# A change to a kernel

A Trainium2 kernel in raw Bass. Each change is traced through the code before it is run; then its result is given, and at the end why.

## The inputs

From the reference program:

~~~python
kernel_name = 'mk_gnn_resnorm_d1_gnn_r32_bd027d'
_drawn_inputs = setup_inputs
def setup_inputs(seed: int=0):
    np.random.seed(seed)
    _w = jnp.asarray
    def _rec_inputs():
        import jax
        import jax.numpy as jnp
        _gk = jax.random.key(seed)
        x = -0.000202 + 1 * jax.random.normal(jax.random.fold_in(_gk, 1), (50000, 128), jnp.float32)
        _s = jax.random.randint(jax.random.fold_in(_gk, 2), (12500,), 0, 50000, jnp.int32)
        _d = jax.random.randint(jax.random.fold_in(_gk, 3), (12500,), 0, 50000, jnp.int32)
        _loop = jnp.arange(50000, dtype=jnp.int32)
        src = jnp.concatenate([_s, _d, _loop])
        dst = jnp.concatenate([_d, _s, _loop])
        _o = jnp.argsort(dst, stable=True)
        src = src[_o]
        dst = dst[_o]
        return (x, src, dst)
    x, src, dst = _rec_inputs()
    def _L0_gnn_setup():
        import jax, jax.numpy as jnp
        import numpy as np
        NUM_LAYERS = 4
        HIDDEN = 128
        N_NODES = 50000
        N_EDGES = 25000
        def _gru_cell(inp, h, w_ih, w_hh, b_ih, b_hh):
            gi = inp @ w_ih.T + b_ih
            gh = h @ w_hh.T + b_hh
            i_r, i_z, i_n = jnp.split(gi, 3, axis=-1)
            h_r, h_z, h_n = jnp.split(gh, 3, axis=-1)
            r = jax.nn.sigmoid(i_r + h_r)
            z = jax.nn.sigmoid(i_z + h_z)
            n = jnp.tanh(i_n + r * h_n)
            return (1.0 - z) * n + z * h
        key = jax.random.key(seed)
        ks = jax.random.split(key, 8)
        s = 1.0 / np.sqrt(HIDDEN)
        node_embed = jax.random.normal(ks[0], (N_NODES, HIDDEN), dtype=jnp.float32)
        edge_index = jax.random.randint(ks[1], (2, N_EDGES), 0, N_NODES, dtype=jnp.int64)
        weight = jax.random.normal(ks[2], (NUM_LAYERS, HIDDEN, HIDDEN), dtype=jnp.float32) * s
        w_ih = jax.random.normal(ks[3], (3 * HIDDEN, HIDDEN), dtype=jnp.float32) * s
        w_hh = jax.random.normal(ks[4], (3 * HIDDEN, HIDDEN), dtype=jnp.float32) * s
        b_ih = jax.random.normal(ks[5], (3 * HIDDEN,), dtype=jnp.float32) * s
        b_hh = jax.random.normal(ks[6], (3 * HIDDEN,), dtype=jnp.float32) * s
        return {'node_embed': node_embed, 'edge_index': edge_index, 'weight': weight, 'w_ih': w_ih, 'w_hh': w_hh, 'b_ih': b_ih, 'b_hh': b_hh}
    _L0_gnn_all = _L0_gnn_setup()
    _L0_gnn_in = {k: v for k, v in _L0_gnn_all.items() if k in ('weight', 'w_ih', 'w_hh', 'b_ih', 'b_hh')}
    del _L0_gnn_all
    return {'x': x, 'src': src, 'dst': dst, 'L0_gnn_weight': _L0_gnn_in['weight'], 'L0_gnn_w_ih': _L0_gnn_in['w_ih'], 'L0_gnn_w_hh': _L0_gnn_in['w_hh'], 'L0_gnn_b_ih': _L0_gnn_in['b_ih'], 'L0_gnn_b_hh': _L0_gnn_in['b_hh']}
def setup_inputs(seed=0):
    import zlib
    import numpy as np
    out = dict(_drawn_inputs(seed))
    spreads = {}
    factors = {}
    for name, (base, spread) in spreads.items():
        noise = np.random.default_rng([zlib.crc32(name.encode()), seed]).standard_normal(out[name].shape)
        drawn = base * np.exp(spread * noise) if base else spread * noise
        out[name] = jnp.asarray(drawn.astype(out[name].dtype))
    for name, factor in factors.items():
        out[name] = (out[name] * factor).astype(out[name].dtype)
    return out
~~~

## The kernel

This version passes the check below. Parts that the changes do not touch are left out, as marked.

~~~python
from contextlib import ExitStack
import concourse.bass as bass
from concourse import mybir
F32 = mybir.dt.float32
F32R = mybir.dt.float32r
I32 = mybir.dt.int32
U8 = mybir.dt.uint8
ALU = mybir.AluOpType
ACT = mybir.ActivationFunctionType
P = 128
BANK = 512
D = 128
ROWS = 125
SIXTEENTHS = 112
RPP = 4
BLK = ROWS * RPP
CP = ROWS
COLS = RPP * CP
SP = ROWS + 1
HPITCH = COLS + 2
PARTS = (slice(0, SIXTEENTHS), slice(SIXTEENTHS, ROWS))
SPANS = ((0, 42), (42, 84), (84, SP))
TILES = len(SPANS)
WIDTHS = tuple(RPP * (min(hi, ROWS) - lo) for lo, hi in SPANS)
FROM = tuple(RPP * lo for lo, hi in SPANS)
SELW = RPP * SP
CAP = TILES * P
HALF = COLS // 2
RING = 5
UNROLL = 10
# ... lines 31 to 36 left out
ROUNDS = 15
SLOTS = 8 * ROUNDS
def live(r):
    return max(0, 160 - 28 * r), WIN - 19 * r
EPS = 1e-5
ROWLAG = 2
# ... lines 43 to 49 stand in the diff
V_WEIGHTS = V_BIAS + 1
V_KEYS = V_WEIGHTS + 6 + 2
V_SRC = V_KEYS + 2 * ROUNDS - 1 + 4
V_SLOTS = V_SRC + 1
V_CHECKS = V_SLOTS + 6
V_IDX = V_CHECKS + 1
V_TABLES = V_IDX + 1
V_FLAG = V_TABLES + 1
def build(nc, x, src, dst, weight, w_ih, w_hh, b_ih, b_hh, out):
    N = x.shape[0]
    E = src.shape[0]
    L = weight.shape[0]
    NB = N // BLK
    GROUPS = NB // UNROLL
# ... lines 64 to 67 left out
    assert NB * BLK == N and GROUPS * UNROLL == NB and EP * EC == E and NCH * CHUNK == E and NB <= P and EP <= P
# ... lines 69 to 71 left out
    columns = [None] + [nc.dram_tensor(f"columns_{l}", [NB, P, COLS], F32, kind="Internal").ap() for l in range(1, L)]
    def rows_of(t, b):
        v = t.rearrange("(b p k) f -> b p (k f)", p=ROWS, k=RPP)
# ... lines 75 to 78 left out
    with ctx:
# ... lines 80 to 88 left out
        node_of_col = sb("node_of_col", [P, SELW])
# ... lines 90 to 98 left out
        bsum = sb("bsum", [P, 3])
# ... lines 100 to 110 left out
        sel8_mem = sb("sel8", [P, max(NB * SELW, 4 * words[0])], U8)
        sel8 = sel8_mem[:, 0:NB * SELW].rearrange("p (b c) -> p b c", c=SELW)
# ... lines 113 to 137 left out
        before = sb("before", [CHUNK, CHUNK])
# ... lines 139 to 149 left out
        zeros = early(RPP * D)[0:ROWS, :]
# ... lines 151 to 153 left out
        sel = sb("sel", [P, 2, SELW], F32R)
        hT = sb("hT", [P, RING, COLS])
        h_hi = sb("h_hi", [P, RING * HPITCH], F32R)
        h_lo = sb("h_lo", [P, RING * HPITCH], F32R)
        aggT = sb("aggT", [P, COLS])
        a_hi = sb("a_hi", [P, RING, COLS], F32R)
        a_lo = sb("a_lo", [P, RING, COLS], F32R)
        rg = sb("rg", [P, COLS])
        zg = sb("zg", [P, COLS])
        narg = sb("narg", [P, COLS])
        diff = sb("diff", [P, COLS])
        newT = sb("newT", [P, RING, COLS])
        o_rows = sb("o_rows", [ROWS, RING, RPP * D])
        x_rows = sb("x_rows", [ROWS, RING, RPP * D])
        y_rows = sb("y_rows", [ROWS, UNROLL, RPP * D])
        new_flat = newT[:, :, :].rearrange("p r n -> p (r n)")
        y_flat = y_rows[:, :, :].rearrange("p r n -> p (r n)")
# ... lines 171 to 175 left out
        bn = sb("bn", [ROWS, UNROLL, RPP, 6])
        mv = sb("mv", [ROWS, UNROLL, RPP, 4])
        veps = sb("veps", [ROWS, UNROLL, RPP])
        rstd = sb("rstd", [ROWS, UNROLL, RPP])
        nmr = sb("nmr", [ROWS, UNROLL, RPP])
        mhalf = sb("mhalf", [ROWS, RING, RPP])
        pH = ps("pH", BANK)
        pA = ps("pA", 2 * BANK)
        pR = ps("pR", BANK)
        pZ = ps("pZ", BANK)
# ... lines 186 to 188 left out
        def spaced(bank):
            return bank[:, 0:RPP * SP].rearrange("p (k r) -> p k r", k=RPP)
        sums_of = spaced(pA)[:, :, 0:ROWS]
# ... lines 192 to 194 left out
        def n_bank(u):
            return (pIN[:, 0:COLS], pA[:, BANK:BANK + COLS])[u % 2]
        def part_of(parts, u):
            at = u % RING * HPITCH
            return parts[:, at:at + COLS]
        def spread(parts, u):
            whole = parts[:, :]
            return bass.AP(whole.tensor, u % RING * HPITCH, [whole.ap[0], [ROWS, RPP], [1, SP]])
        def by_rows(cols):
            return cols.rearrange("p (k r) -> p k r", k=RPP)
        def of_rows(cols, j):
            return by_rows(cols)[:, :, SPANS[j][0]:min(SPANS[j][1], ROWS)]
        def sums_of_tile(bank, j):
            return spaced(bank)[:, :, SPANS[j][0]:SPANS[j][1]]
        def sums_of_rows(bank, j):
            return spaced(bank)[:, :, SPANS[j][0]:min(SPANS[j][1], ROWS)]
        def first_bank(j):
            return (pA, pA[:, BANK:2 * BANK], pIN)[j]
# ... lines 213 to 262 left out
        s_z = sem("z_gate")
# ... lines 264 to 267 left out
        s_e = sem("z_times_difference")
# ... lines 269 to 280 left out
        s_clear = sem("sums_cleared")
# ... lines 282 to 292 left out
        def blocks(eng, step):
            for u in range(UNROLL):
                step(0, u, u == 0, False)
            with eng.Fori(1, GROUPS - 1) as i:
                for u in range(UNROLL):
                    step(i, u, False, False)
            for u in range(UNROLL):
                step(GROUPS - 1, u, False, u == UNROLL - 1)
        def after(i, u, k=1):
            i, u = i + (u + k) // UNROLL, (u + k) % UNROLL
            return UNROLL * i + u, u, i
        def on_from(l, i, u, k):
            if exists(i, u, k):
                b, v, j = after(i, u, k)
                return l, b, v, j
            if l < L - 1:
                return l + 1, (u + k) % UNROLL, (u + k) % UNROLL, 0
            return None
# ... lines 311 to 314 left out
        def turn(i, u):
            return UNROLL // RING * i + u // RING
        def half_done(i, u, at):
            if u % RING != at % RING:
                return None
            first = u - at
# ... lines 321 to 324 left out
        def exists(i, u, k):
            return not isinstance(i, int) or UNROLL * i + u + k < NB
# ... lines 327 to 333 left out
        def _(sp):
# ... lines 335 to 365 left out
            def fast_path():
                for l in range(L):
# ... lines 368 to 409 left out
                    else:
                        for k in range(OUTLAG, 0, -1):
                            if k <= RING:
                                sp.wait_ge(s_olast, RING - k + 1)
                            store(l, NB - k, UNROLL - k, True)
# ... lines 415 to 417 left out
            def general_path():
                sp.wait_ge(s_pH, PRE)
                for u in range(RING):
                    sp.wait_ge(s_xld[u], 32)
                for l in range(L):
# ... lines 423 to 427 left out
                    def edge_row(r, first):
                        if not (first and l == 0):
# ... lines 430 to 438 left out
                    def one(b, first):
                        if not (first and l == 0):
# ... lines 441 to 446 left out
                        sp.dma_start(y_rows[:, 1, :], rows_of(edge_sum, b)).then_inc(s_agld, 16)
# ... lines 448 to 457 left out
        def _(pool):
# ... lines 459 to 461 left out
            nc.gpsimd.iota(node_of_col[:, :], [[1, RPP], [RPP, SP]], base=0, channel_multiplier=0,
# ... lines 463 to 476 left out
            for parts in (h_hi, h_lo):
                pads = parts[:, :].bitcast(F32).rearrange("p (r c) -> p r c", c=HPITCH)[:, :, COLS:HPITCH]
# ... lines 479 to 491 left out
            for l, whole in enumerate((rg, zg, narg, diff)):
# ... lines 493 to 496 left out
            def split_h(l, b, u, behind=None, whole=False, ready=1):
                cols = slice(0, COLS if whole or l == L - 1 else HALF)
                pool.wait_ge(s_hhi, l * NB + b + ready)
                if behind is not None:
                    pool.wait_ge(s_e, behind)
# ... lines 502 to 507 left out
            def gather(l, b, u, t, used):
# ... lines 509 to 511 left out
                if isinstance(b, int) and b < RING and l == 0:
# ... lines 513 to 516 left out
                for j in range(TILES):
                    pool.indirect_dma_start(
                        out=gath[:, u % RING, j, :], out_offset=None, in_=states[l],
                        in_offset=bass.IndirectOffsetOnAxis(ap=idx[:, u % RING, j:j + 1], axis=0),
                        bounds_check=last_node, oob_is_err=False).then_inc(
                            s_gath0[j] if isinstance(b, int) and b == 0 else s_gath[u % RING], 16)
            for c in range(PRE):
# ... lines 524 to 526 left out
            def fast_path():
                for l in range(L):
                    def step(i, u, first, last):
                        b = UNROLL * i + u
                        if first and l:
# ... lines 532 to 535 left out
                        coming = on_from(l, i, u, PRE)
                        if coming:
                            split_h(*coming[:3], l * NB + b if exists_before(i, u, 1) else None)
# ... lines 539 to 541 left out
                        if exists(i, u, RING):
                            gather(l, b + RING, u, turn(i, u) + 1, True)
                    blocks(pool, step)
                    if l == L - 1:
                        root(slice(RING, UNROLL - LATE), TURNS - 1)
                        root(slice(UNROLL - LATE, UNROLL), TURNS)
            def general_path():
                for l in range(L):
                    def edge_row(r, first):
# ... lines 551 to 565 left out
                    def one(b, first):
                        split_h(l, b, 0, None, True, PRE + 1)
# ... lines 568 to 577 left out
        def _(pe):
            pe.wait_ge(s_const, 7)
            pe.wait_ge(s_v, V_ONEHOT)
            for j in range(TILES):
                last = nc.tensor.matmul(pA[0:NB, j * (MF + 1):(j + 1) * (MF + 1)], onehot[0:EP, j * NB:(j + 1) * NB],
# ... lines 583 to 593 left out
            for l, bank in enumerate((pZ, pHN, pIN, pH)):
                nc.tensor.matmul(bank[:, 0:3 * D], wT[:, l, :], wihT[:, :], start=True, stop=True).then_inc(s_wf, 1)
            def at_least(s, value, start):
                if not start:
                    pe.wait_ge(s, value)
            def turn_h(g, u, loaded, loads, start):
                pe.wait_ge(loaded, 16 * loads)
                at_least(s_hhi, g, start)
                for k in range(RPP):
                    last = nc.tensor.transpose(pH[:, k * CP:k * CP + ROWS], x_rows[:, u % RING, k * D:(k + 1) * D],
                                               ident[0:ROWS, 0:ROWS])
# ... lines 605 to 607 left out
            for c in range(PRE):
                turn_h(c, c, s_xld[c % RING], 2, c == 0)
            pe.wait_ge(s_v, V_SRC)
            for j in range(TILES):
                last = nc.tensor.transpose(pA[:, BANK + j * NB:BANK + (j + 1) * NB],
# ... lines 613 to 615 left out
            for j in range(TILES):
                last = nc.tensor.transpose(pA[:, j * NB:(j + 1) * NB], slot_dl[0:NB, j * P:(j + 1) * P], ident[0:NB, 0:NB])
# ... lines 618 to 622 left out
            def sum_edges(l, b, u, start):
                g = l * NB + b
                at_least(s_alo if l == L - 1 else s_agg, g, start)
                passes = []
                if l == L - 1:
                    pe.wait_ge(s_hlo, g + 1)
                    passes += [(spaced(pA), ident_r[:, :], spread(part, u), begins) for part, begins in ((h_hi, True), (h_lo, False))]
                passes += [(sums_of_tile(pA, j), part[:, u % 2, j, :], selection(u, j), begins)
                           for j in range(TILES) for part, begins in ((g_hi, l < L - 1), (g_lo, False))]
                pe.wait_ge(s_sel, g + 1)
                pe.wait_ge(s_ghi, g + 1)
                pe.wait_ge(s_glo, g + 1)
                for k, (to, rows, cols, begins) in enumerate(passes):
                    ends = k == len(passes) - 1 if l == L - 1 else not begins
                    last = nc.tensor.matmul(to, rows, cols, start=begins, stop=ends)
                last.then_inc(s_pA, 1)
# ... lines 639 to 649 left out
            def r_on_state(l, b, u, start, halves, ready=1):
                g = l * NB + b
                pe.wait_ge(s_hlo, g + ready)
                if halves:
                    pe.wait_ge(s_hlov, g + 1 - PRE)
                at_least(s_r, g, start)
                product(l, u, pR[:, 0:COLS], 0, ("state",), True, False)
            def hn_on_state(l, b, u, start):
                at_least(s_t1, l * NB + b, start)
                product(l, u, pHN[:, 0:COLS], 2, ("state",)).then_inc(s_HN, 1)
            def sum_first(l, start):
                at_least(s_alo if l == L - 1 else s_agg, l * NB, start)
# ... lines 662 to 672 left out
                                     stop=True).then_inc(s_pA if ends(j) else s_pA0, 1)
            def r_on_sums(l, b, u):
                pe.wait_ge(s_alo, l * NB + b + 1)
                product(l, u, pR[:, 0:COLS], 0, ("in",), False, True).then_inc(s_R, 1)
            def n_on_sums(l, b, u, reused):
                if reused is not None:
# ... lines 679 to 688 stand in the diff
            def turn_back(l, b, u, start, added=None):
                g = l * NB + b
                pe.wait_ge(s_new, g + 1)
                if l == L - 1:
                    if start:
                        pe.wait_ge(s_o, l * NB)
                    elif added is not None:
                        pe.wait_ge(s_y, added)
                else:
                    at_least(s_o, g, start and l == 0)
                bank = bank_of_rows(l, u)
                for k in range(RPP):
                    last = nc.tensor.transpose(bank[0:ROWS, k * D:(k + 1) * D], newT[:, u % RING, k * CP:k * CP + ROWS],
                                               ident[:, :])
                last.then_inc(s_pO, 1)
            def fast_path():
                for l in range(L):
                    def step(i, u, first, last):
                        b = UNROLL * i + u
                        start = first and l == 0
                        ramp = isinstance(i, int) and i == 0 and u < RAMP
                        r_on_state(l, b, u, start, l < L - 1 and (l > 0 or exists_before(i, u, PRE)))
                        if not start:
                            hn_on_state(l, b, u, start)
                        if first:
                            sum_first(l, start)
                        if first and l:
                            z_on_state(l, 0, 0, start)
# ... lines 717 to 738 stand in the diff
                                      pb - 1 if exists_before(i, u, 3) else None)
                        if l == 0 and exists(i, u, 4):
                            nb, nu, ni = after(i, u, 4)
                            turn_h(nb, nu, s_xld[nu % RING], 2 * (turn(ni, nu) + 1), False)
                        if last:
                            turn_back(l, b, u, False, b - 1)
                    blocks(pe, step)
            def general_path():
                for l in range(L):
                    def edge_row(r, first):
                        k = l * NCH + r
                        pe.wait_ge(s_ediag, k + 1)
                        nc.tensor.matmul(pZ[0:CHUNK, 0:CHUNK], ones[0:CHUNK, 0:CHUNK], e_diag[:, :],
# ... lines 752 to 758 left out
                        edge_row(r, False)
                    def one(b, first):
                        start = first and l == 0
                        turn_h(PRE + l * NB + b, 0, s_load[0], l * NB + b + 1, False)
                        pe.wait_ge(s_agld, 16 * (l * NB + b + 1))
# ... lines 764 to 770 stand in the diff
                        hn_on_state(l, b, 0, start)
                        r_on_sums(l, b, 0)
                        n_on_sums(l, b, 0, None if start else l * NB + b)
                        z_product(l, b, 0, start)
                        turn_back(l, b, 0, first, b)
# ... lines 776 to 783 left out
        def _(act):
            act.wait_ge(s_const, 7)
            nc.scalar.activation(gate[:, :], ones[:, 0:1], ACT.Sigmoid)
# ... lines 787 to 791 left out
            for l, bank in enumerate((pZ, pHN, pIN, pH)):
                act.wait_ge(s_wf, l + 1)
                nc.scalar.copy(wf_hi[:, l, :], bank[:, 0:3 * D]).then_inc(s_wfc, 1)
                nc.scalar.copy((rg, zg, narg, diff)[l][:, 0:3 * D], bank[:, 0:3 * D]).then_inc(s_full, 1)
            def copy_turned(g, u):
                act.wait_ge(s_pH, g + 1)
                nc.scalar.copy(hT[:, u % RING, :], pH[:, 0:COLS]).then_inc(s_hT, 1)
                nc.scalar.copy(part_of(h_hi, u), pH[:, 0:COLS]).then_inc(s_hhi, 1)
# ... lines 800 to 802 left out
            for c in range(1, PRE):
# ... lines 804 to 810 left out
            def high_gathered(l, b, u, t):
                act.wait_ge(s_gath[u % RING], 16 * TILES * (TURNS * l + t + 1 if u % RING else (TURNS - 1) * l + t))
                nc.scalar.copy(g_hi[:, u % 2, :, :].rearrange("p j d -> p (j d)"),
                               gath[:, u % RING, :, :].rearrange("p j d -> p (j d)")).then_inc(s_ghi, 1)
            def widen(l, b, u):
                if l == 0:
                    act.wait_ge(s_sel8, TILES * (b + 1))
                    act.nop(nofuse=True)
                nc.scalar.copy(sel[:, u % 2, :], sel8[:, bass.ds(b, 1), :].rearrange("p o c -> p (o c)")).then_inc(s_sel, 1)
            def high_part(l, b, u, summed=False):
                act.wait_ge(s_pA if summed else s_agg, l * NB + b + 1)
                nc.scalar.copy(by_rows(a_hi[:, u % RING, :]), sums_of if summed else by_rows(aggT[:, :])).then_inc(s_ahi, 1)
# ... lines 823 to 829 left out
            def r_gate(l, b, u, start):
                g = l * NB + b
                if not start:
                    act.wait_ge(s_t1, g)
                act.wait_ge(s_R, g + 1)
                nc.scalar.activation(rg[:, :], pR[:, 0:COLS], ACT.Sigmoid, bias=bsum[:, 0:1]).then_inc(s_r, 1)
            def n_gate(l, b, u):
                act.wait_ge(s_t2, l * NB + b + 1)
# ... lines 838 to 844 stand in the diff
                    act.wait_ge(s_store[u % RING], 32 * stored)
                nc.scalar.copy(o_rows[:, u % RING, :], pO[0:ROWS, 0:RPP * D]).then_inc(s_o, 1)
            def normalise(u, stored, shifted, part):
                if part == 0:
                    act.wait_ge(s_store[u % RING], 32 * stored)
                    act.wait_ge(s_nmr, shifted)
                for k in range(part * RPP // 2, (part + 1) * RPP // 2):
                    last = nc.scalar.activation(o_rows[:, u % RING, k * D:(k + 1) * D], y_rows[:, u, k * D:(k + 1) * D],
                                                ACT.Identity, bias=nmr[:, u, k:k + 1], scale=rstd[:, u, k:k + 1])
                if part:
                    last.then_inc(s_o, 1)
            def normalise_in_place(u, shifted, columns):
                act.wait_ge(s_nmr, shifted)
                for k in range(columns):
                    row = y_rows[:, u, k * D:(k + 1) * D]
                    last = nc.scalar.activation(row, row, ACT.Identity, bias=nmr[:, u, k:k + 1], scale=rstd[:, u, k:k + 1])
                last.then_inc(s_o, 1)
            def fast_path():
                for l in range(L):
                    final = l == L - 1
                    lag = OUTLAG if final else 2
                    def earlier(t):
                        return None if l == 0 and isinstance(t, int) and t == 0 else TURNS * l + t
                    def rows(i, u):
                        if not final and exists_before(i, u, lag):
                            pb, pu, pi = after(i, u, -lag)
                            rows_out(l, pb, pu, earlier(turn(pi, pu)))
                    def normal(i, u, part):
                        if final and exists_before(i, u, lag):
                            pb, pu, pi = after(i, u, -lag)
                            normalise(pu, earlier(turn(pi, pu)), turn(pi, pu) + 1, part)
                    def step(i, u, first, last):
                        b = UNROLL * i + u
                        if first:
                            for c in range(2):
                                widen(l, c, c)
                            first_gathered(l, 0)
                            first_gathered(l, 1)
                            first_high_part(l, 0)
# ... lines 884 to 936 stand in the diff
                        if final:
                            normalise_in_place(pu, turn(pi, pu) + (1 if k > LATE else 2), RPP if k > RING else RPP // 2)
                        else:
                            rows_out(l, pb, pu, earlier(turn(pi, pu)))
            def general_path():
                act.wait_ge(s_hlo, PRE)
                for l in range(L):
                    def one(b, first):
                        copy_turned(PRE + l * NB + b, 0)
                        high_part(l, b, 0)
                        r_gate(l, b, 0, first and l == 0)
                        n_gate(l, b, 0)
                        z_gate(l, b, 0)
                        if l < L - 1:
                            rows_out(l, b, 0, None if first and l == 0 else l * NB + b)
# ... lines 952 to 962 left out
        def _(dve):
# ... lines 964 to 980 left out
            found = pA[n_, 0:TILES * (MF + 1)].rearrange("p (j m) -> p j m", j=TILES)
# ... lines 982 to 992 left out
            done(v.scalar_tensor_tensor(wide_c[0:EP, :], wide_a[0:EP, :], 1.0, wide_b[0:EP, :],
                                        ALU.is_equal, ALU.mult, accum_out=sums[0:EP, 0:1]))
# ... lines 995 to 999 left out
            done(v.tensor_tensor(bsum[:, :], bih[:, :], bhh[:, :], ALU.add))
# ... lines 1001 to 1009 left out
            done(v.scalar_tensor_tensor(tmp_c[n_, :, :], tmp_a[n_, :, :], 0.0, tmp_b[n_, :, :], ALU.is_ge, ALU.mult))
            for j in range(TILES):
                last = v.scalar_tensor_tensor(tmp_b[n_, j, :], tmp_a[n_, j, :], float(WIDTHS[j]), tmp_c[n_, j, :],
                                              ALU.is_lt, ALU.mult, accum_out=sums[n_, 4 + j:5 + j])
# ... lines 1014 to 1018 left out
            done(v.tensor_tensor(tmp_a[n_, :, :], dl_i[n_, :, :].bitcast(F32), tmp_b[n_, :, :], ALU.mult))
# ... lines 1020 to 1041 left out
            done(v.tensor_scalar(slot_tmp[n_, :], slot_ok_i[n_, :], -65536.0, 65536.0, ALU.mult, ALU.add))
# ... lines 1043 to 1058 left out
            of_blocks = pA[:, BANK:BANK + TILES * NB].rearrange("p (j b) -> p j b", j=TILES)
# ... lines 1060 to 1063 left out
            v.tensor_copy(edge_dl[:, :, :].rearrange("p j b -> p (j b)"), pA[:, 0:TILES * NB])
# ... lines 1065 to 1067 left out
            def select(b, u, j):
                v.tensor_scalar(sel8[:, bass.ds(b, 1), sel_at[j]:sel_at[j + 1]].rearrange("p o (k r) -> p (o k) r", k=RPP),
                                spaced(node_of_col)[:, :, SPANS[j][0]:SPANS[j][1]], edge_dl[:, j, bass.ds(b, 1)],
                                None, ALU.is_equal).then_inc(s_sel8, 1)
            for j in range(TILES):
                select(0, 0, j)
# ... lines 1074 to 1076 left out
            def low_gathered(l, b, u):
                dve.wait_ge(s_ghi, l * NB + b + 1)
                v.tensor_tensor(g_lo[:, u % 2, :, :], gath[:, u % RING, :, :], g_hi[:, u % 2, :, :].bitcast(F32),
                                ALU.subtract).then_inc(s_glo, 1)
            def low_h(l, b, u):
                dve.wait_ge(s_hhi, l * NB + b + 1)
                v.tensor_tensor(part_of(h_lo, u)[:, HALF:COLS], hT[:, u % RING, HALF:COLS],
                                part_of(h_hi, u)[:, HALF:COLS].bitcast(F32), ALU.subtract).then_inc(s_hlov, 1)
            def low_part(l, b, u, summed=False):
                dve.wait_ge(s_ahi, l * NB + b + 1)
                if summed:
                    dve.wait_ge(s_pA, l * NB + b + 1)
                v.tensor_tensor(by_rows(a_lo[:, u % RING, :]), sums_of if summed else by_rows(aggT[:, :]), by_rows(a_hi[:, u % RING, :].bitcast(F32)),
                                ALU.subtract).then_inc(s_alo, 1)
            def aggregate(l, b, u, start=False):
                g = l * NB + b
                if not start:
                    dve.wait_ge(s_alo, g)
                dve.wait_ge(s_hhi, g + 1)
                dve.wait_ge(s_pA, g + 1)
                v.tensor_tensor(by_rows(aggT[:, :]), sums_of, by_rows(hT[:, u % RING, :]), ALU.add).then_inc(s_agg, 1)
# ... lines 1098 to 1114 left out
            def r_times_hn(l, b, u):
# ... lines 1116 to 1118 left out
                v.scalar_tensor_tensor(narg[:, :], pHN[:, 0:COLS], bhh[:, 2:3], rg[:, :],
                                       ALU.add, ALU.mult).then_inc(s_t1, 1)
# ... lines 1121 to 1123 left out
                dve.wait_ge(s_t1, g + 1)
                v.tensor_tensor(narg[:, :], n_bank(u), narg[:, :], ALU.add).then_inc(s_t2, 1)
            def difference(l, b, u):
                dve.wait_ge(s_n, l * NB + b + 1)
                v.tensor_tensor(diff[:, :], hT[:, u % RING, :], n_bank(u), ALU.subtract).then_inc(s_d, 1)
            def product(l, b, u):
# ... lines 1130 to 1136 stand in the diff
                    dve.wait_ge(s_cstore[u % RING], 16 * stored)
                if turned is not None:
                    dve.wait_ge(s_pO, turned)
                dve.wait_ge(s_e, g + 1)
                v.tensor_tensor(newT[:, u % RING, :], diff[:, :], n_bank(u), ALU.add).then_inc(s_new, 1)
            def residual(b, u, xu, loads, written=None):
# ... lines 1143 to 1146 left out
                v.scalar_tensor_tensor(y_rows[:, u, :], x_rows[:, xu, :], 2.0,
                                       bank_of_rows(L - 1, u)[0:ROWS, 0:RPP * D], ALU.mult, ALU.add).then_inc(s_y, 1)
            def row_stats(b, u):
                dve.wait_ge(s_y, b + 1)
                for k in range(RPP):
                    last = v.bn_stats(bn[:, u, k, :], y_rows[:, u, k * D:(k + 1) * D])
# ... lines 1153 to 1158 left out
            def squared_difference(s, k):
                dve.wait_ge(s_mv, 2 * k + 1)
                v.scalar_tensor_tensor(mv[:, s, :, 3], mv[:, s, :, 2], 0.25, mv[:, s, :, 2],
                                       ALU.mult, ALU.mult).then_inc(s_mv, 1)
            def variance(s, k):
                dve.wait_ge(s_mv, 2 * k + 2)
                v.scalar_tensor_tensor(veps[:, s, :], mv[:, s, :, 1], 1.0 / D, mv[:, s, :, 3],
                                       ALU.mult, ALU.add).then_inc(s_eps, 1)
            def shift(s, k):
                dve.wait_ge(s_rstd, k + 1)
                v.scalar_tensor_tensor(nmr[:, s, :], mv[:, s, :, 0], -0.5, rstd[:, s, :],
                                       ALU.mult, ALU.mult).then_inc(s_nmr, 1)
            def fast_path():
                for l in range(L):
                    final = l == L - 1
                    def renew(b, u, i):
                        g = l * NB + b
                        t = turn(i, u)
                        again = not (isinstance(t, int) and t == 0 and l == 0)
                        new_state(l, b, u, (TURNS * l + t if not final else TURNS * l) if again else None,
                                  g - RING + 1 if again else None)
                    def remainder(b, u, i):
                        later = not (isinstance(i, int) and i == 0)
                        residual(b, u, u % RING, TURNS + turn(i, u) + 1, l * NB + b - UNROLL + 1 if later else None)
                    def step(i, u, first, last):
                        b = UNROLL * i + u
                        if first:
                            if l == 0:
                                for j in range(TILES):
                                    select(1, 1, j)
                            first_low_gathered(l, 0)
                            if not final:
                                first_aggregate(l, 0, l == 0)
                            first_low_gathered(l, 1)
                            first_low_part(l, 0)
                            if not final:
                                first_aggregate(l, 1, l == 0)
                            first_low_gathered(l, 2)
                            first_low_part(l, 1)
# ... lines 1198 to 1267 stand in the diff
                                low_h(*coming[:3])
                    blocks(dve, step)
                    if final:
                        def last_rows(k):
                            u = UNROLL - k
                            dve.wait_ge(s_nmr, turn(GROUPS - 1, u) + (1 if k > LATE else 2))
                            for c in range(RPP // 2, RPP):
                                row = y_rows[:, u, c * D:(c + 1) * D]
                                last = v.tensor_scalar(row, row, rstd[:, u, c:c + 1], nmr[:, u, c:c + 1], ALU.mult, ALU.add)
                            last.then_inc(s_olast, 1)
                        ahead = slice(RING, UNROLL - LATE), TURNS - 1
                        late = slice(UNROLL - LATE, UNROLL), TURNS
# ... lines 1280 to 1282 left out
                        for k in range(LATE, 0, -1):
                            remainder(NB - k, UNROLL - k, GROUPS - 1)
                            row_stats(NB - k, UNROLL - k)
# ... lines 1286 to 1288 left out
                        variance(*late)
                        for k in range(RING, LATE, -1):
                            last_rows(k)
                        shift(*late)
                        for k in range(LATE, 0, -1):
# ... lines 1294 to 1300 stand in the diff
                        dve.wait_ge(s_eld[l], 2 * 16 * (r + 1))
                        v.tensor_copy(e_dstf[:, :], e_dst[:, :]).then_inc(s_ev, 1)
                        dve.wait_ge(s_ev, 5 * k + 1)
                        v.tensor_scalar(e_diag[:, :], ident[0:CHUNK, 0:CHUNK], e_dstf[:, :], None,
                                        ALU.mult).then_inc(s_ediag, 1)
                        dve.wait_ge(s_ebc, k + 1)
                        v.tensor_scalar(e_same[:, :], pZ[0:CHUNK, 0:CHUNK], e_dstf[:, :], None,
                                        ALU.is_equal).then_inc(s_ev, 1)
                        dve.wait_ge(s_ev, 5 * k + 2)
                        v.scalar_tensor_tensor(e_junk[:, :], e_same[:, :], 1.0, before[:, :], ALU.mult, ALU.mult,
                                               accum_out=e_dup[:, :]).then_inc(s_ev, 1)
                        dve.wait_ge(s_ev, 5 * k + 3)
                        v.scalar_tensor_tensor(e_at[:, :], e_dup[:, :], 65536.0, e_dstf[:, :],
                                               ALU.mult, ALU.add).then_inc(s_ev, 1)
# ... lines 1315 to 1319 left out
                    def one(b, first):
                        dve.wait_ge(s_pA, l * NB + b + 1)
                        v.tensor_copy(by_rows(aggT[:, :]), sums_of).then_inc(s_agg, 1)
                        low_part(l, b, 0)
                        r_times_hn(l, b, 0)
                        n_argument(l, b, 0)
                        for work in (difference, product, new_state):
# ... lines 1327 to 1360 left out
~~~

## The check

Each version is built for the chip and then run in the instruction-level simulator with its race detector on. The run must end, and the outputs must be finite and agree with the reference within bounds. A version can fail by a data race, a semaphore race, a deadlock, NaN or inf, wrong values, a read of memory that it has not written, or a refusal by the build. The simulator fills memory that was never written with NaN and refuses most reads of bytes that still belong to an earlier tile.

## Change 1, to the kernel above

~~~diff
--- before.py
+++ after.py
@@ -43,7 +43,8 @@
 OUTLAG = 9
 PRE = 3
 LATE = 2
-RAMP = 4
+RAMP = 3
+AHEAD = 4
 V_ONEHOT = 4
 V_ROWS = V_ONEHOT + 4
 V_BIAS = V_ROWS + 5 + 1
@@ -679,10 +680,10 @@
                     pe.wait_ge(s_new, reused)
                 product(l, u, n_bank(u), 2, ("in",)).then_inc(s_IN, 1)
             def z_product(l, b, u, start):
-                at_least(s_e, l * NB + b, start)
+                at_least(s_z, l * NB + b, start)
                 product(l, u, pZ[:, 0:COLS], 1, ("in", "state")).then_inc(s_Z, 1)
             def z_on_state(l, b, u, start):
-                at_least(s_e, l * NB + b, start)
+                at_least(s_z, l * NB + b, start)
                 product(l, u, pZ[:, 0:COLS], 1, ("state",), True, False)
             def z_on_sums(l, u):
                 product(l, u, pZ[:, 0:COLS], 1, ("in",), False, True).then_inc(s_Z, 1)
@@ -717,22 +718,19 @@
                         r_on_sums(l, b, u)
                         if start:
                             hn_on_state(l, b, u, start)
-                        if ramp and u == 3:
-                            sum_edges(l, 4, 4, False)
                         n_on_sums(l, b, u, l * NB + b - 1 if l or exists_before(i, u, 2) else None)
-                        if ramp and u == 2:
-                            sum_edges(l, 3, 3, False)
-                        elif not ramp and exists(i, u, 2):
-                            sum_edges(l, *after(i, u, 2)[:2], False)
+                        if ramp and not first:
+                            sum_edges(l, u + 1, u + 1, False)
                         if start:
                             turn_h(PRE, PRE, s_xld[PRE % RING], 2, False)
                         if first and l:
                             z_on_sums(l, u)
                         else:
                             z_product(l, b, u, start)
-                        if ramp and u != 2:
-                            nu = 5 if u == 3 else u + 1
-                            sum_edges(l, nu, nu, False)
+                        if first:
+                            sum_edges(l, 1, 1, False)
+                        if exists(i, u, 2) and not (ramp and u < RAMP - 1):
+                            sum_edges(l, *after(i, u, 2)[:2], False)
                         if not first:
                             pb, pu, _ = after(i, u, -1)
                             turn_back(l, pb, pu, isinstance(i, int) and pb == 0,
@@ -764,7 +762,7 @@
                         pe.wait_ge(s_clear, 1)
                         at_least(s_agg, l * NB + b, start)
                         for k in range(RPP):
-                            last = nc.tensor.transpose(pA[:, k * CP:k * CP + ROWS], y_rows[:, 1, k * D:(k + 1) * D],
+                            last = nc.tensor.transpose(pA[:, k * SP:k * SP + ROWS], y_rows[:, 1, k * D:(k + 1) * D],
                                                        ident[0:ROWS, 0:ROWS])
                         last.then_inc(s_pA, 1)
                         r_on_state(l, b, 0, start, False, PRE + 1)
@@ -838,7 +836,7 @@
                 nc.scalar.activation(n_bank(u), narg[:, :], ACT.Tanh, bias=bih[:, 2:3]).then_inc(s_n, 1)
             def z_gate(l, b, u):
                 act.wait_ge(s_Z, l * NB + b + 1)
-                nc.scalar.activation(pZ[:, 0:COLS], pZ[:, 0:COLS], ACT.Sigmoid, bias=bsum[:, 1:2]).then_inc(s_z, 1)
+                nc.scalar.activation(zg[:, :], pZ[:, 0:COLS], ACT.Sigmoid, bias=bsum[:, 1:2]).then_inc(s_z, 1)
             def rows_out(l, b, u, stored):
                 act.wait_ge(s_pO, l * NB + b + 1)
                 if stored is not None:
@@ -884,53 +882,54 @@
                             first_gathered(l, 2)
                             first_high_part(l, 1)
                             first_high_part(l, 2)
-                        ramp = isinstance(i, int) and i == 0 and u < RAMP
+                            high_gathered(l, 1, 1, 0)
+                        opening = isinstance(i, int) and i == 0
+                        ramp = opening and u < RAMP
+                        def gathered(k):
+                            if exists(i, u, k):
+                                nb, nu, ni = after(i, u, k)
+                                high_gathered(l, nb, nu, turn(ni, nu))
+                        def widened(k):
+                            if exists(i, u, k):
+                                widen(l, *after(i, u, k)[:2])
                         if not ramp:
                             rows(i, u)
+                            if final and exists(i, u, 1):
+                                high_part(l, *after(i, u, 1)[:2], final)
                         r_gate(l, b, u, first and l == 0)
+                        if not final and not ramp and exists(i, u, 1):
+                            high_part(l, *after(i, u, 1)[:2], final)
+                        if opening and u >= RAMP - 1:
+                            gathered(2)
                         if ramp:
-                            if u == 1:
-                                high_gathered(l, 2, 2, 0)
                             rows(i, u)
-                            if u == 3:
-                                widen(l, 5, 5)
+                        if ramp and u == RAMP - 1:
+                            high_part(l, RAMP, RAMP, final)
+                        if opening and u:
+                            widened(2)
                         coming = on_from(l, i, u, PRE)
                         if coming:
                             nl, nb, nu, ni = coming
                             high_h(nl, nb, nu, TURNS * (nl - 1) + turn(ni, nu) + 1)
-                            if nl == l and not ramp:
-                                high_gathered(l, nb, nu, turn(ni, nu))
-                                if not final:
-                                    widen(l, nb, nu)
-                        if ramp and u == 0:
-                            high_gathered(l, 1, 1, 0)
+                        if not opening or u == UNROLL - 1:
+                            gathered(3)
+                            if not final:
+                                widened(3)
+                        normal(i, u, 0)
                         if ramp and u == 1:
-                            widen(l, 3, 3)
-                        if ramp and u == 2:
-                            widen(l, 4, 4)
-                        if ramp and u == 3:
-                            high_gathered(l, 5, 5, 1)
-                        normal(i, u, 0)
+                            high_part(l, 2, 2, final)
                         n_gate(l, b, u)
-                        if ramp and u:
-                            high_part(l, *after(i, u, 1)[:2], final)
-                        if ramp and u == 2:
-                            high_gathered(l, 4, 4, 0)
-                        if not ramp and exists(i, u, 2):
-                            high_part(l, *after(i, u, 2)[:2], final)
+                        if first:
+                            high_part(l, 1, 1, final)
+                        if ramp and u == 1:
+                            gathered(2)
                         z_gate(l, b, u)
-                        if final and not ramp and exists(i, u, 3):
-                            widen(l, *after(i, u, 3)[:2])
+                        if first:
+                            gathered(2)
+                            widened(2)
+                        if final and (not opening or u == UNROLL - 1):
+                            widened(3)
                         normal(i, u, 1)
-                        if ramp and u == 0:
-                            high_part(l, 1, 1, final)
-                            widen(l, 2, 2)
-                        if ramp and u == 1:
-                            high_gathered(l, 3, 3, 0)
-                        if ramp and u == 3:
-                            high_gathered(l, 6, 6, 1)
-                            high_part(l, 5, 5, final)
-                            widen(l, 6, 6)
                     blocks(act, step)
                     for k in range(lag, 0, -1):
                         pb, pu, pi = after(GROUPS, 0, -k)
@@ -1130,7 +1129,7 @@
                 g = l * NB + b
                 dve.wait_ge(s_z, g + 1)
                 dve.wait_ge(s_d, g + 1)
-                v.tensor_tensor(diff[:, :], pZ[:, 0:COLS], diff[:, :], ALU.mult).then_inc(s_e, 1)
+                v.tensor_tensor(diff[:, :], zg[:, :], diff[:, :], ALU.mult).then_inc(s_e, 1)
             def new_state(l, b, u, stored=None, turned=None):
                 g = l * NB + b
                 if stored is not None:
@@ -1198,70 +1197,70 @@
                             if not final:
                                 first_aggregate(l, 2, l == 0)
                             first_low_part(l, 2)
+                            low_gathered(l, 1, 1)
                             if l == 0:
-                                for c in range(2, RAMP):
+                                for c in range(2, AHEAD):
                                     for j in range(TILES):
                                         select(c, c, j)
                         added = final and exists_before(i, u, ROWLAG)
                         half = half_done(i, u, RING + ROWLAG) if final else None
                         shifted = half_done(i, u, OUTLAG) if final else None
-                        ramp = isinstance(i, int) and i == 0 and u < RAMP
+                        opening = isinstance(i, int) and i == 0
+                        ramp = opening and u < RAMP
+                        coming = on_from(l, i, u, PRE)
+                        coming = coming if coming and coming[0] < L - 1 else None
+                        def summed():
+                            if not final:
+                                aggregate(l, *after(i, u, 1)[:2])
+                        def divided():
+                            low_part(l, *after(i, u, 1)[:2], final)
+                        def gathered(k):
+                            if exists(i, u, k):
+                                low_gathered(l, *after(i, u, k)[:2])
                         if last:
                             renew(*after(i, u, -1))
+                        if not ramp and exists(i, u, 1):
+                            summed()
+                            if final:
+                                divided()
                         r_times_hn(l, b, u)
-                        if ramp and u == 1:
-                            low_gathered(l, 2, 2)
+                        if ramp and not first:
+                            summed()
+                        if final and u == RAMP - 1 and ramp:
+                            divided()
+                        if opening and u >= RAMP - 1:
+                            gathered(2)
                         if shifted:
                             shift(*shifted)
                         if not first and not last:
                             renew(*after(i, u, -1))
                         n_argument(l, b, u)
-                        if ramp and u == 0:
-                            low_gathered(l, 1, 1)
-                        if ramp and u == 3:
-                            low_gathered(l, 5, 5)
                         if added:
                             remainder(*after(i, u, -ROWLAG))
                             row_stats(*after(i, u, -ROWLAG)[:2])
-                        summed = after(i, u, 1 if ramp else 2)[:2] if exists(i, u, 2) else None
-                        if ramp and u == 0:
-                            difference(l, b, u)
-                        if not final and summed:
-                            aggregate(l, *summed)
+                        if first:
+                            summed()
+                        elif exists(i, u, 1) and not (final and (not ramp or u == RAMP - 1)):
+                            divided()
                         if half:
                             moments(*half, RING * (half[1] + 1))
-                        if l == 0 and exists(i, u, RAMP) and not ramp:
+                        if l == 0 and exists(i, u, AHEAD):
                             for j in range(TILES):
-                                select(*after(i, u, RAMP)[:2], j)
-                        if not (ramp and u == 0):
-                            difference(l, b, u)
+                                select(*after(i, u, AHEAD)[:2], j)
+                        difference(l, b, u)
                         if half:
                             squared_difference(*half)
-                        if not ramp and exists(i, u, 3):
-                            low_gathered(l, *after(i, u, 3)[:2])
-                        coming = on_from(l, i, u, PRE)
-                        coming = coming if coming and coming[0] < L - 1 else None
-                        if coming and not ramp and not last:
+                        if first:
+                            divided()
+                        if ramp and u < RAMP - 1:
+                            gathered(2)
+                        if not opening or u == UNROLL - 1:
+                            gathered(3)
+                        if coming and not last:
                             low_h(*coming[:3])
-                        if summed:
-                            low_part(l, *summed, final)
-                        if ramp and u == 3 and not final:
-                            aggregate(l, 5, 5)
-                        if ramp and u == 2:
-                            low_gathered(l, 4, 4)
                         product(l, b, u)
-                        if coming and ramp:
-                            low_h(*coming[:3])
                         if half:
                             variance(*half)
-                        if ramp and u == 1:
-                            low_gathered(l, 3, 3)
-                        if ramp and u == 3:
-                            low_part(l, 5, 5, final)
-                            low_gathered(l, 6, 6)
-                        if l == 0 and ramp:
-                            for j in range(TILES):
-                                select(RAMP + u, RAMP + u, j)
                         if last:
                             renew(b, u, i)
                             if coming:
@@ -1294,7 +1293,7 @@
                             last_rows(k)
             def general_path():
                 dve.wait_ge(s_zero, 9)
-                v.memset(pA[:, 0:COLS], 0.0).then_inc(s_clear, 1)
+                v.memset(pA[:, 0:SELW], 0.0).then_inc(s_clear, 1)
                 for l in range(L):
                     def edge_row(r, first):
                         k = l * NCH + r
~~~

### Trace

1. Hunks in order.
   - Constants: `RAMP` 4→3, new `AHEAD = 4`.
   - PE: `z_product`/`z_on_state` wait on `s_z` instead of `s_e` (bank pZ). `sum_edges` calls are reordered (pA, `s_pA`).
   - General path: transposes land at pitch `SP`.
   - ACT: `z_gate` writes SBUF `zg` instead of pZ. The order of `high_part`, `high_gathered` and `widen` changes (a_hi, g_hi, sel).
   - DVE: `product` reads `zg`. `aggregate`, `low_part`, `low_gathered`, `low_h` and `select` are reordered. The general memset widens to `SELW`.

2. Does the weaker `s_z` wait protect pZ? Its only reader after a product is now `z_gate`, which increments `s_z`. For block g, `at_least(s_z, g)` means gate g-1 has read pZ. DVE no longer touches pZ in `product`, so the removed `s_e` wait guarded nothing else in that bank.

3. Can `z_gate(g)` overwrite `zg` while `product(g-1)` reads it? `z_gate` itself waits only for `s_Z`. On ACT, `n_gate(g)` precedes it and waits `s_t2 >= g+1`. DVE runs `renew(g-1)` before `n_argument(g)`, and `new_state` holds `dve.wait_ge(s_e, g + 1)` for its own block, so product g-1 is complete before `s_t2` reaches g+1. At a layer's first block, the previous last step ran `renew(b, u, i)` with the same wait. The general path runs `new_state` each block. Ordered.

4. `zg` also carries the setup copy of layer 1's weights, read on Pool in a loop mostly left out. `narg` carries layer 2's copy, later in that loop, and is written by `r_times_hn(0)` before `n_gate(0)` can pass `s_t2`. Whatever guards the unchanged `narg` write therefore reaches `z_gate(0)` too. `zg` is F32 `[P, COLS]`, and an SBUF output for ScalarE and input for VectorE is legal.

5. PE count of sums. u=0: `sum_edges(1)` after z. u=1: block 2 after `n_on_sums`. u=2: block 3, then block 4 because `RAMP - 1` is 2. u=3: block 5, then b+2 each step. Step 97 issues 99; 98 and 99 issue none. Each block is summed once and in order.

6. First trip, u=0. ACT has widened 0 and 1 and run `high_gathered(l, 1, 1, 0)`; DVE ran `low_gathered(l, 1, 1)`. So PE's `sum_edges(1)` finds sel, ghi and glo at 2. DVE `aggregate(1)` follows `n_argument(0)`; ACT `high_part(1)` follows `n_gate(0)`; DVE `low_part(1)` follows `difference(0)`. ACT then does `z_gate(0)`, `high_gathered(2)` and `widen(2)`. DVE `low_gathered(2)` sits before `product(0)`, and waits on ACT work that needs only `s_Z` from PE. `low_h(3)` needs `high_h(3)`, whose `turn_h(PRE, ...)` precedes z on PE. No cycle.

7. u=1. PE `r_on_sums(1)` needs `s_alo` 2, set in DVE step 0. `sum_edges(2)` needs `s_agg` 2 and gathered 2, both from step 0. DVE `aggregate(2)` follows `r_times_hn(1)`. ACT takes `high_part(2)` before `n_gate(1)`; DVE takes `low_part(2)` after `n_argument(1)`, which needs `s_IN`, issued before that sum. ACT then runs `high_gathered(3)` before `z_gate(1)`, so DVE's `low_gathered(3)` before `product(1)` is fed. `widen(3)` needs select 3, done at the start under `AHEAD`.

8. u=2. `sum_edges(3)` has its operands. DVE `aggregate(3)` comes after `r_times_hn(2)`. ACT `high_gathered(4)`, `high_part(3)` and `widen(4)` come before `n_gate(2)`. PE's later `sum_edges(4)` needs `s_agg` 4, ghi 5, sel 5 and glo 5: all are reached before anything that depends on it. Select 4 ran in DVE step 0. u=3: `aggregate(4)` opens the step and needs `s_pA` 5, from the end of PE step 2. ACT's `rows_out(1)` needs `turn_back(1)`, also at PE step 2's end, and `renew(1)` preceded it.

9. Do the two-slot buffers race? `high_gathered` waits only on `s_gath`, so the guard for `g_hi[k % 2]` is an earlier `high_part(k-2)`, waiting on `s_agg` or `s_pA`. Pairs on ACT: gather 2 after part 0; 3 after part 1; 4 after part 2; 5 in step 3 after part 3. At u=9 gather 11 follows part 9, and gather 12 follows part 10, taken early in that step. A middle step b gathers b+3 after part b+1. `widen` satisfies the same pairing. `g_lo` is ordered through `s_ghi`. Safe.

10. Counts at the change of pace: opening steps gather b+2, u=9 gathers 11 and 12, step 10 gathers 13; DVE's calls match. Widen likewise, with the final layer's `widened(3)` after z. `turn` gives 1 for block 5 and 2 for block 10, agreeing with the `s_gath` formula, which skips block 0 on slot 0.

11. Final layer: non-ramp `high_part(b+1)` precedes `r_gate(b)`, and `divided()` opens DVE's step. Both need `sum_edges(b+1)` from PE step b-1. The next sum waits `s_alo` b+2, met there. At u=2 `divided()` runs once, because the later `elif` excludes it; at u=0 and u=1 it also runs once. `s_hlo` b+3 comes from Pool step b-1, behind product b-2 only. `remainder(b-2)` needs `turn_back(b-2)` from PE step b-1. No cycle.

12. aggT: `aggregate(b+1)` waits `s_alo` b+1, and `low_part(b)` ran a step earlier after `s_ahi`. n banks: `n_on_sums(b)` still waits for `renew(b-2)`, issued in DVE step b-1. Selects run 0, 1, 2, 3, then b+4, keeping `s_sel8` monotonic by block.

13. General path: pitch 126 now agrees with `sums_of`; the last transpose ends at 3*126+125 = 503 and the memset covers 504, within 512. Legal.

14. Hidden lines (`sum_first`, the start of `gather`, the first-block helpers) are unchanged, and their callers keep their relative order. The riskiest new access is ACT's write of `zg`, closed by `renew`'s `s_e` wait before `n_argument`. No fault is reached, so the forecast is that the version passes.

Verdict before the run: it passes the check (chance of passing: 88 in 100).

### Result

The version passed the check. It also gave the right result on a Trainium2 chip.

## Why change 1 passed

A near version deadlocked:

~~~text
DeadlockException: Deadlock detected!
simulate(): machine quiescent with 28 timeline(s) still parked — deadlock:
  core 0 I-10602: parked on SemWait { wait: SyncWait { sync_type: semaphore, id: 164, ant_name: Some("agg_made"), wait_mode: sem_ge_imm, wait_value: Some(2), wait_reg: None }, receive_overhead_ns: 8 }
  core 0 I-13832: parked on SemWait { wait: SyncWait { sync_type: semaphore, id: 163, ant_name: Some("edges_summed"), wait_mode: sem_ge_imm, wait_value: Some(2), wait_reg: None }, receive_overhead_ns: 7 }
[cut]
~~~

From that version to this one:

~~~diff
--- before.py
+++ after.py
@@ -726,7 +726,8 @@
                         if first and l:
                             z_on_sums(l, u)
-                            sum_edges(l, 1, 1, False)
                         else:
                             z_product(l, b, u, start)
+                        if first:
+                            sum_edges(l, 1, 1, False)
                         if exists(i, u, 2) and not (ramp and u < RAMP - 1):
                             sum_edges(l, *after(i, u, 2)[:2], False)
@@ -762,5 +763,5 @@
                         at_least(s_agg, l * NB + b, start)
                         for k in range(RPP):
-                            last = nc.tensor.transpose(pA[:, k * CP:k * CP + ROWS], y_rows[:, 1, k * D:(k + 1) * D],
+                            last = nc.tensor.transpose(pA[:, k * SP:k * SP + ROWS], y_rows[:, 1, k * D:(k + 1) * D],
                                                        ident[0:ROWS, 0:ROWS])
                         last.then_inc(s_pA, 1)
@@ -1293,5 +1294,5 @@
             def general_path():
                 dve.wait_ge(s_zero, 9)
-                v.memset(pA[:, 0:COLS], 0.0).then_inc(s_clear, 1)
+                v.memset(pA[:, 0:SELW], 0.0).then_inc(s_clear, 1)
                 for l in range(L):
                     def edge_row(r, first):
~~~

The easiest place to break was PE's first step in layer 0. With `RAMP = 3`, the call for block u+2 is skipped at u=0, and `if ramp and not first` skips too, so block 1 is summed only by

`if first:` / `sum_edges(l, 1, 1, False)`

The near version kept that call inside `if first and l:`. At l=0 PE takes the `else`, and block 1's sum is never issued. The increment that should raise `s_pA` from 1 to 2 is missing; PE's next one, from `sum_edges(2)` in step 1, stands behind `r_on_sums(1)`.

DVE's `aggregate(1)` then stays on `dve.wait_ge(s_pA, g + 1)`, value 2. ACT's `high_part(1)` stays on `s_agg` at 2, which only `aggregate(1)` could supply. The two printed waits, `edges_summed` at 2 and `agg_made` at 2, fit these; likely I-13832 is the DVE wait and I-10602 the ACT wait, as the message names neither engine nor line. PE would in turn stop at `r_on_sums(1)`, `s_alo` at 2; that wait is in no printed line.

The deciding rule comes from code and message: each waited count needs an issued increment. Issued after z in every layer, the call needs only operands prepared before `aggregate(1)`, so no cycle forms. The chip run agrees with the simulator; no chip run of the near version is shown.

The trace in hindsight. The forecast was right. Steps 5 and 6 decided it: block 1's sum is issued in every layer, with its operands ready.

Step 6 is false in "waits on ACT work that needs only `s_Z` from PE". Before `high_gathered(2)`, ACT passes `high_part(1)`, which waits `s_agg` at 2 and so depends on PE's `sum_edges(1)` raising `s_pA` to 2. That is the edge the near version lost; here it is met.

Step 11 is false in "behind product b-2 only". That `split_h` also waits `s_hhi` at l*NB + b + 3.

Step 4's guard on the weight copy in `zg`, and step 14's first-block helpers, rested on left-out lines. The pass shows no race there on the path the check ran.

To carry over. When start-up work is moved between a first-block branch and the steady loop, list the producer call for each early block in layer 0 and in later layers separately, and match every waited count to an issued increment.
